# Sharing the pair normalisation between the scalar and vector engines, and alternating the order of the root and angle stages on the scalar engine

A Trainium2 kernel in raw Bass, reviewed for correctness before it was run.

## The reference

~~~python
import numpy as np
import jax
import jax.numpy as jnp
def _softmax(x, axis=-1):
    return jax.nn.softmax(x, axis=axis)
def _gelu(x):
    return jax.nn.gelu(x, approximate=True)
def _silu(x):
    return jax.nn.silu(x)
def _sigmoid(x):
    return jax.nn.sigmoid(x)
def _layernorm(x, axis=-1, eps=1e-5):
    m = jnp.mean(x, axis=axis, keepdims=True)
    v = jnp.var(x, axis=axis, keepdims=True)
    return (x - m) / jnp.sqrt(v + eps)
def _scatter_add(tgt, idx, src, axis=0):
    return tgt.at[idx].add(src)
def _segment_sum(src, seg, n):
    return jax.ops.segment_sum(src, seg, n)
kernel_name = 'mk_conv_preact_d2_conv_nchw32_f63137'
def setup_inputs(seed: int = 0):
    np.random.seed(seed)
    _w = jnp.asarray
    def _rec_inputs():
        import jax
        import jax.numpy as jnp
        _gk = jax.random.key(seed)
        x = 7.22e-05 + 1 * jax.random.normal(jax.random.fold_in(_gk, 1), (4, 32, 256, 256), jnp.float32)
        return x
    x = _rec_inputs()
    def _L0_conv_setup():
        import jax, jax.numpy as jnp
        import numpy as np
        PI = np.pi
        EPS_A = 0.0001
        def _frft_1d(x, a):
            a = jnp.clip(a, EPS_A, 2.0 - EPS_A)
            N = x.shape[-1]
            x = jnp.fft.ifftshift(x, axes=-1)
            alpha = a * PI / 2.0
            tan_a2 = jnp.tan(a * PI / 4.0)
            sin_a = jnp.sin(alpha)
            n = jnp.arange(N, dtype=jnp.float32) - N // 2
            c1 = jnp.exp(-1j * PI * n ** 2 * tan_a2 / N)
            c2 = jnp.exp(-1j * PI * n ** 2 / (N * sin_a))
            y = jnp.fft.ifft(jnp.fft.fft(x * c1, axis=-1) * c2, axis=-1)
            y = y * c1 / jnp.sqrt(jnp.abs(sin_a) + 1e-12)
            return jnp.fft.fftshift(y, axes=-1)
        def _frft2d(x, ax, ay):
            y = _frft_1d(x, ay)
            y = jnp.swapaxes(_frft_1d(jnp.swapaxes(y, -1, -2), ax), -1, -2)
            return y
        key = jax.random.key(seed)
        kx, = jax.random.split(key, 1)
        B, C, H, W = (4, 32, 256, 256)
        x = jax.random.normal(kx, (B, C, H, W), dtype=jnp.float32)
        alpha = jnp.float32(0.5)
        w = jnp.zeros((C, 2 * C), dtype=jnp.float32)
        w = w.at[jnp.arange(C), jnp.arange(C)].set(1.0)
        return {'x': x, 'alpha': alpha, 'w': w}
    _L0_conv_all = _L0_conv_setup()
    _L0_conv_in = {k: v for k, v in _L0_conv_all.items() if k in ('alpha', 'w', )}
    del _L0_conv_all
    def _L1_conv_setup():
        import jax, jax.numpy as jnp
        import numpy as np
        key = jax.random.key(seed)
        k1, k2 = jax.random.split(key)
        x = jax.random.normal(k1, (8, 32, 252, 252), dtype=jnp.float32)
        weight = jax.random.normal(k2, (32, 32, 5, 5), dtype=jnp.float32)
        return {'x': x, 'weight': weight}
    _L1_conv_all = _L1_conv_setup()
    _L1_conv_in = {k: v for k, v in _L1_conv_all.items() if k in ('weight', )}
    del _L1_conv_all
    return {
        "x": x,
        "L0_conv_alpha": _L0_conv_in["alpha"],
        "L0_conv_w": _L0_conv_in["w"],
        "L1_conv_weight": _L1_conv_in["weight"],
    }
def reference(x, L0_conv_alpha, L0_conv_w, L1_conv_weight):
    import jax
    import jax.numpy as jnp
    def _L0_conv_ref(x, alpha, w):
        import jax, jax.numpy as jnp
        import numpy as np
        PI = np.pi
        EPS_A = 0.0001
        def _frft_1d(x, a):
            a = jnp.clip(a, EPS_A, 2.0 - EPS_A)
            N = x.shape[-1]
            x = jnp.fft.ifftshift(x, axes=-1)
            alpha = a * PI / 2.0
            tan_a2 = jnp.tan(a * PI / 4.0)
            sin_a = jnp.sin(alpha)
            n = jnp.arange(N, dtype=jnp.float32) - N // 2
            c1 = jnp.exp(-1j * PI * n ** 2 * tan_a2 / N)
            c2 = jnp.exp(-1j * PI * n ** 2 / (N * sin_a))
            y = jnp.fft.ifft(jnp.fft.fft(x * c1, axis=-1) * c2, axis=-1)
            y = y * c1 / jnp.sqrt(jnp.abs(sin_a) + 1e-12)
            return jnp.fft.fftshift(y, axes=-1)
        def _frft2d(x, ax, ay):
            y = _frft_1d(x, ay)
            y = jnp.swapaxes(_frft_1d(jnp.swapaxes(y, -1, -2), ax), -1, -2)
            return y
        Xc = x.astype(jnp.complex64)
        Y = _frft2d(Xc, alpha, alpha)
        out = jnp.concatenate([jnp.abs(Y), jnp.angle(Y) / PI], axis=1)
        out = jnp.einsum('oc,bchw->bohw', w, out)
        return out.astype(x.dtype)
    def _L1_conv_ref(x, weight):
        import jax, jax.numpy as jnp
        import numpy as np
        k = weight.shape[-1]
        p = k // 2
        xp = jnp.pad(x, ((0, 0), (0, 0), (p, p), (p, p)), mode='reflect')
        H, W = (xp.shape[-2], xp.shape[-1])
        wp = jnp.zeros((weight.shape[0], weight.shape[1], H, W), dtype=x.dtype)
        wp = wp.at[:, :, :k, :k].set(weight)
        shift = -k // 2
        wp = jnp.roll(wp, shift=(shift, shift), axis=(-2, -1))
        x_fft = jnp.fft.fft2(xp)
        w_fft = jnp.fft.fft2(wp)
        out_fft = jnp.einsum('bihw,oihw->bohw', x_fft, w_fft)
        out = jnp.fft.ifft2(out_fft).real
        return out[:, :, p:-p, p:-p]
    def _gn(v, G=16, eps=1e-5):
        B_, C_, H_, W_ = v.shape
        g = v.reshape(B_, G, C_ // G, H_, W_)
        m = jnp.mean(g, axis=(2, 3, 4), keepdims=True)
        s = jnp.var(g, axis=(2, 3, 4), keepdims=True)
        return ((g - m) / jnp.sqrt(s + eps)).reshape(v.shape)
    def _ln_c(v, eps=1e-6):
        m = jnp.mean(v, axis=1, keepdims=True)
        s = jnp.var(v, axis=1, keepdims=True)
        return (v - m) / jnp.sqrt(s + eps)
    def _ln_t(v, eps=1e-5):
        m = jnp.mean(v, axis=-1, keepdims=True)
        s = jnp.var(v, axis=-1, keepdims=True)
        return (v - m) / jnp.sqrt(s + eps)
    def _to_tokens(v):
        B_, C_, H_, W_ = v.shape
        return v.reshape(B_, C_, H_ * W_).transpose(0, 2, 1)
    def _from_tokens(t, like):
        B_, C_, H_, W_ = like.shape
        return t.transpose(0, 2, 1).reshape(B_, C_, H_, W_)
    x = x + _L0_conv_ref(_gn(x), L0_conv_alpha, L0_conv_w)
    x = x + _L1_conv_ref(_gn(x), L1_conv_weight)
    return x
_drawn_inputs = setup_inputs
def setup_inputs(seed=0):
    import zlib
    import numpy as np
    out = dict(_drawn_inputs(seed))
    spreads = {}
    factors = {}
    for name, (base, spread) in spreads.items():
        noise = np.random.default_rng([zlib.crc32(name.encode()), seed]).standard_normal(out[name].shape)
        drawn = base * np.exp(spread * noise) if base else spread * noise
        out[name] = jnp.asarray(drawn.astype(out[name].dtype))
    for name, factor in factors.items():
        out[name] = (out[name] * factor).astype(out[name].dtype)
    return out
~~~

## The kernel before

This version passed the check below.

Parts that the change does not touch are left out, as marked.

~~~python
from contextlib import ExitStack
import numpy as np
import concourse.bass as bass
from concourse import mybir
P = 128
F32 = mybir.dt.float32
F16 = mybir.dt.float16
I32 = mybir.dt.int32
ALU = mybir.AluOpType
ACT = mybir.ActivationFunctionType
AX_X = mybir.AxisListType.X
PI = float(np.float32(np.pi))
PI_LOW = float(np.pi - np.float64(np.float32(np.pi)))
HALF_PI = float(np.float32(np.pi / 2))
HALF_PI_LOW = float(np.pi / 2 - np.float64(np.float32(np.pi / 2)))
TWO_PI_A = 6.28125
TWO_PI_B = float(np.float32(2 * np.pi - TWO_PI_A))
TWO_PI_C = float(np.float32(2 * np.pi - TWO_PI_A - np.float64(np.float32(2 * np.pi - TWO_PI_A))))
ROUND = 12582912.0
X_SCALE = 64.0
G_SCALE = 4096.0
EPS = 1e-5
def frft_conv_kernel(nc, x, alpha, grid_sq, dft_cos, dft_sin, mix_w, conv_w, tap, quad_mean, out, x1_dram):
    B, C, H, W = x.shape
    Q = P // C
    NPAIR = C // 2
    NB = H // P
    EW, OW = W // 2 + 1, W // 2 - 1
    NBLK = H // Q + 1
    NUNIT = NBLK // 2 + 1
    HALF = NUNIT // 2
    ROWS = (HALF * 2 * Q, HALF * 2 * Q + Q)
    RMAX = ROWS[1]
    EXT = H + 4
    WP = W + 4
    KT = 5
    NOUT = H // Q // 2
    AHEAD = 3
    LINKS1 = 10
    LINKS2 = 14
    CB = 5
    assert P == Q * C and NB == 2 and NBLK == 65 and NUNIT == 33 and NOUT == 2 * HALF
    with ExitStack() as ctx:
        def sb(name, shape, dt=F32):
            return ctx.enter_context(nc.sbuf_tensor(name, shape, dt))
        psum = ctx.enter_context(nc.psum_tensor("psum", [P, 8, 512], F32))
        arena = sb("arena", [P, 8 * RMAX * C // 2])
        Zflat = arena[:, :].bitcast(F16).rearrange("p (l n) -> p l n", l=8)
        Z = arena[:, :].bitcast(F16).rearrange("p (t k r c) -> p t k r c", t=2, k=4, c=C)
# ... lines 50 to 59 left out
        neg_mid = sb("neg_mid", [1, 2, EW], F16)
        mixw = sb("mixw", [P, 2, P])
        convw = sb("convw", [P, 2, 2, KT, P], F16)
        convw_raw = sb("convw_raw", [P, 2, KT, P])
        middle = sb("middle", [P, 2, P])
        tapm = sb("tapm", [P, 2, P])
        quadm = sb("quadm", [P, P])
        ones = sb("ones", [P, P])
        tiny = sb("tiny", [P, 1])
        raw = sb("raw", [P, 2, 2, NB, W])
        fold = sb("fold", [P, 2, 2, 2, NB, P])
        split = sb("split", [P, 4, 2, 2, 2, NB, P], F16)
        res = sb("res", [P, 4, 2, W])
        trf = sb("trf", [P, 4, 2, 2, W])
        odd = sb("odd", [P, 2, 2, 2 * OW])
        sq = sb("sq", [P, 2, 2, 2, W])
        mag = sb("mag", [P, 4, 2, W])
        ang = sb("ang", [P, 4, 2, W])
        stat_in = sb("stat_in", [P, 2, 2 * W])
        x1t = sb("x1t", [P, CB, WP])
        conv_in = sb("conv_in", [P, 2, 2, CB, WP], F16)
        outs = sb("outs", [P, 2, 2, W])
        ang_s = sb("ang_s", [P, 3, 3])
        sc = sb("sc", [P, 16])
        bst1 = sb("bst1", [P, C, 6])
        mv1 = sb("mv1", [P, NPAIR, 2])
        gn1 = sb("gn1", [P, 6, NPAIR])
        bst2 = sb("bst2", [P, NBLK, 6])
        gn2 = sb("gn2", [P, 16])
        wmax = sb("wmax", [P, 3])
        names = """primed consts_in first_in0 first_in1 parts_done gcol_hi gcol_lo gcol_ready setup_p setup_v setup_a setup_mm g_ready mid_in link raw_in0 raw_in1 norm_done raw_n raw_hi raw_lo
            s1_mm s1_free z_hi zmid_in s2_mm y_free odd_done sq_done sum_done r_done d_done rec_done u_done at_done
            sgn_done ang_done mix_mm x1_done st2_done res_in0 res_in1 res_in2 res_in3 x1_out0 x1_out1 x1_out2 x1_out3
            st_in0 st_in1 st1_done st1_v st1_p st1_a gn2_v gn2_p gn2_a w_in w_ready link1 link2
            xc_in xc_pad xc_n xc_hi xc_lo cv_mm cv_free cv_out0 cv_out1""".split()
        S = {n: ctx.enter_context(nc.semaphore(n)) for n in names}
        raw_in = [S["raw_in0"], S["raw_in1"]]
        res_in = [S[f"res_in{i}"] for i in range(4)]
        x1_out = [S[f"x1_out{i}"] for i in range(4)]
        st_in = [S["st_in0"], S["st_in1"]]
        first_in = [S["first_in0"], S["first_in1"]]
        cv_out = [S["cv_out0"], S["cv_out1"]]
        x_rows = x.rearrange("b c (k p) w -> b p c k w", p=P)
        x_stat = x.rearrange("b c (p r) w -> b p c (r w)", p=P)
        sums1 = psum[:, 5, 192:192 + 2 * NPAIR]
        sums1_sq = psum[:, 5, 224:224 + NPAIR]
        sums2 = psum[:, 5, 240:244]
        def rows_of(s, n):
            return psum[:, 2 * s:2 * s + 2, :].rearrange("p j (i r) -> p (j i) r", i=2)[:, :, 0:n]
        PRIME = {"raw_n": 2, "raw_lo": 2, "s1_free": 4, "y_free": 2, "cv_free": 2, "cv_out0": 64, "cv_out1": 64,
                 "st1_done": 2, "xc_lo": 1, "w_ready": 1, "x1_out0": 16, "x1_out1": 16, "x1_out2": 16, "x1_out3": 16}
        def wait(eng, name, n):
            eng.wait_ge(S[name], n + PRIME.get(name, 0))
        class Pair:
            def __init__(self, p, j, c, k):
                self.p, self.j, self.c, self.k = p, j, c, k
        def walk(eng, step, n, start, ahead):
            for u, pair in ((0, Pair(0, 0, 0, 0)), (1, Pair(1, 1, 0, 0)), (2, None)):
                start(u)
                step(u, u, pair)
            with eng.Fori(0, 3) as i:
# ... lines 121 to 126 left out
        class Half:
            def __init__(self, b, h, conv, stats):
# ... lines 129 to 133 left out
                self.rows = ROWS[h]
            def has(self, v):
                return not isinstance(v, int) or 0 <= v < self.n
            def blocks(self, v):
                return 1 if isinstance(v, int) and v == HALF else 2
            def next_chunk(self, pair):
# ... lines 140 to 160 left out
        GCOL = ((0, 0, EW), (3 * EW, 1, OW))
# ... lines 162 to 172 left out
        def _(sp):
            sp.dma_start(grid[:, 0, :], grid_sq).then_inc(S["consts_in"], 16)
            sp.dma_start(sc[:, 0:1], alpha.to_broadcast([P, 1])).then_inc(S["consts_in"], 16)
            sp.dma_start(dft[:, 0, :, :], dft_cos.rearrange("(k p) m -> p k m", p=P)).then_inc(S["consts_in"], 16)
            sp.dma_start(dft[:, 1, :, :], dft_sin.rearrange("(k p) m -> p k m", p=P)).then_inc(S["consts_in"], 16)
            sp.dma_start(mixw[:, :, :], mix_w).then_inc(S["consts_in"], 16)
            sp.dma_start(tapm[:, :, :], tap).then_inc(S["consts_in"], 16)
            sp.dma_start(quadm[:, :], quad_mean).then_inc(S["consts_in"], 16)
            sp.dma_start(convw_raw[:, :, :, :], conv_w).then_inc(S["w_in"], 16)
            def load_stats(b, p):
                wait(sp, "st1_done", b * C + 2 * p)
                for k in range(2):
                    sp.dma_start(stat_in[:, k, :], x_stat[bass.ds(b, 1), :, bass.ds(2 * p + k, 1), :]
                                 .rearrange("b p c n -> (b p) (c n)")).then_inc(st_in[k], 16)
            def load_raw(hf, g, k, free=False):
                if not free:
                    wait(sp, "raw_n", hf.pairs + g - 1)
                sp.dma_start(raw[:, k, :, :, :], x_rows[bass.ds(hf.b, 1), :, bass.ds(2 * g, 2), :, :]
                             .rearrange("b p c k w -> (b p) c k w")).then_inc(raw_in[k], 16)
            sp.wait_ge(S["primed"], 1)
            for g in range(C // 4):
                if g >= 2:
                    wait(sp, "st1_done", 4 * (g - 1))
                sp.dma_start(four_channels(g % 2), x_stat[0, :, 4 * g:4 * g + 4, :]).then_inc(first_in[g % 2], 16)
            sp.wait_ge(S["g_ready"], 2)
            sp.wait_ge(S["setup_p"], 1)
            for r, (t, im) in enumerate(((0, 0), (0, 0), (1, 0), (0, 1), (0, 1), (1, 1))):
                first = neg_mid[0:1, t, :] if im else Grow[0:1, t, 1, 0, 1:1 + EW]
                second = Grow[0:1, t, 1, 0 if im else 1, 1:1 + EW]
                sp.dma_start(Gmid[r:r + 1, 0:EW], first).then_inc(S["mid_in"], 16)
                sp.dma_start(Gmid[r:r + 1, EW:2 * EW], second).then_inc(S["mid_in"], 16)
            def load_res(hf, u, s):
                b, h = hf.b, hf.h
                per = 9 if s == 0 else 8
                wait(sp, f"x1_out{s}", b * (16 * per) + 64 * h + 4 * (u - s))
                for q in range(Q):
                    row = 8 * u + (q - 1 + 8 * HALF * h)
# ... lines 210 to 218 left out
            def load_chunk(cb, e):
                wait(sp, "xc_lo", cb * HALF + e)
                sp.dma_start(x1t[:, :, 1:1 + W], x1_dram[bass.ds(cb, 1), :, bass.ds(4 * e, CB), :]
                             .rearrange("b p j w -> (b p) j w")).then_inc(S["xc_in"], 16)
            def store_out(cb, p, k):
                wait(sp, "cv_free", cb * NOUT + p + 1)
                for q in range(Q):
                    sp.dma_start(out[bass.ds(cb, 1), :, bass.ds(8 * p + q, 2, step=4), :]
                                 .rearrange("b c r w -> (b c) r w"), outs[C * q:C * q + C, k, :, :])\
                      .then_inc(cv_out[k], 16)
            def start_conv(cb):
                for s in range(4):
                    wait(sp, f"x1_out{s}", (cb + 1) * (16 * (9 if s == 0 else 8)))
                load_chunk(cb, 0)
            def pre(hf):
# ... lines 234 to 238 left out
            def half(hf):
# ... lines 240 to 250 left out
                def step(u, s, pair):
# ... lines 252 to 258 left out
                    if hf.has(u - 3):
                        v, t, m = u - 3, (s + 1) % 4, hf.blocks(u - 3)
                        sp.wait_ge(S["x1_done"], hf.first + v + 1)
                        sp.dma_start(x1_dram[bass.ds(b, 1), :, bass.ds(2 * v + 2 * HALF * hf.h, m), :]
                                     .rearrange("b p j w -> (b p) j w"), res[:, t, 0:m, :]).then_inc(x1_out[t], 16)
# ... lines 264 to 268 left out
            def last():
# ... lines 270 to 276 left out
                for k in range(2):
                    wait(sp, f"cv_out{k}", B * HALF * 64)
            pre(Half(0, 0, False, True))
            for k in range(4):
# ... lines 281 to 283 left out
        def _(pool):
# ... lines 285 to 287 left out
            nc.gpsimd.memset(Zmid[:, :], 0.0)
            nc.gpsimd.memset(Gmid[:, :], 0.0).then_inc(S["setup_p"], 1)
            pool.wait_ge(S["gcol_hi"], 1)
            for j in range(2):
                part, hi, lo = gcol_part(j)
                ins = nc.gpsimd.tensor_tensor(lo, part, hi, ALU.subtract)
            ins.then_inc(S["gcol_lo"], 1)
            def pair_lo(hf, g, k):
                pool.wait_ge(S["raw_hi"], hf.pairs + g + 1)
                nc.gpsimd.tensor_tensor(split[:, k, 1], fold[:, k % 2], split[:, k, 0], ALU.subtract)\
                    .then_inc(S["raw_lo"], 1)
            def ahead(hf, k):
                if hf and k < 2:
# ... lines 301 to 305 left out
            def half(hf):
# ... lines 307 to 313 left out
                def step(u, s, pair):
                    if hf.has(u):
                        n = hf.blocks(u)
                        pool.wait_ge(S["sq_done"], hf.first + u + 1)
                        nc.gpsimd.tensor_tensor(sq[:, s % 2, 0, 0:n], sq[:, s % 2, 0, 0:n], sq[:, s % 2, 1, 0:n], ALU.add)\
                            .then_inc(S["sum_done"], 1)
                    if hf.has(u - 1):
                        v, t, m = u - 1, (s + 3) % 4, hf.blocks(u - 1)
                        pool.wait_ge(S["rec_done"], hf.first + v + 1)
                        nc.gpsimd.tensor_tensor(ang[:, t, 0:m], trf[:, t, 0:m, 0, :], sq[:, t % 2, 0, 0:m], ALU.mult)\
                            .then_inc(S["u_done"], 1)
                    if hf.has(u):
                        pool.wait_ge(S["r_done"], hf.first + u + 1)
                        nc.gpsimd.tensor_tensor(sq[:, s % 2, 0, 0:n], sq[:, s % 2, 1, 0:n], mag[:, s, 0:n], ALU.add)\
                            .then_inc(S["d_done"], 1)
# ... lines 329 to 341 left out
        @block.scalar
        def _(act):
            A = nc.scalar
            act.wait_ge(S["setup_v"], 1)
            A.activation(grid[:, 0, :], grid[:, 1, :], ACT.Sin).then_inc(S["setup_a"], 1)
            act.wait_ge(S["setup_v"], 2)
            A.activation(grid[:, 1, :], grid[:, 1, :], ACT.Sin).then_inc(S["setup_a"], 1)
            act.wait_ge(S["parts_done"], 1)
            for j in range(2):
                part, hi, lo = gcol_part(j)
                ins = A.copy(hi, part)
            ins.then_inc(S["gcol_hi"], 1)
            act.wait_ge(S["gcol_lo"], 1)
            for j in range(2):
                _, hi, lo = gcol_part(j)
                for im, to in zip((hi[:, 1, :], lo[:, 1, :]), minus_im(j)):
                    ins = A.activation(to, im, ACT.Copy, scale=-1.0)
            ins.then_inc(S["gcol_ready"], 1)
            def root_of_variance1(b):
                act.wait_ge(S["st1_v"], b * 3 + 3)
                A.activation(gn1[:, 3, :], gn1[:, 1, :], ACT.Sqrt).then_inc(S["st1_a"], 1)
            def root_of_variance2(cb):
                act.wait_ge(S["gn2_v"], cb * 4 + 3)
                A.activation(gn2[:, 5:6], gn2[:, 4:5], ACT.Sqrt).then_inc(S["gn2_a"], 1)
            def pair_hi(hf, g, k):
                wait(act, "raw_n", hf.pairs + g + 1)
                A.copy(split[:, k, 0], fold[:, k % 2]).then_inc(S["raw_hi"], 1)
            def normalise(hf, g, k):
                act.wait_ge(S["link1"], (hf.b + 1) * LINKS1)
                act.wait_ge(raw_in[k], (hf.pairs + g) * 8 + (16 - 8 * k))
                for c in range(2):
                    A.activation(raw[:, k, c], raw[:, k, c], ACT.Identity, bias=gn1[:, 5, bass.ds(g, 1)],
                                 scale=gn1[:, 4, bass.ds(g, 1)]).then_inc(S["norm_done"], 1)
            def chunk_hi(cb, e, k):
                act.wait_ge(S["xc_n"], cb * HALF + e + 1)
                A.copy(conv_in[:, k, 0], x1t[:, :, :]).then_inc(S["xc_hi"], 1)
            def rows_out(cb, p, k, before):
                act.wait_ge(S["cv_mm"], cb * NOUT + p + 1)
                wait(act, f"cv_out{k}", cb * (HALF * 64) + before * 64)
                A.activation(outs[:, k, :, :], psum[:, 6 + k, :].rearrange("p (j w) -> p j w", j=2),
                             ACT.Identity, bias=gn2[:, 8:9], scale=gn2[:, 9:10]).then_inc(S["cv_free"], 1)
            def ahead(hf, k):
                if hf and k == 0:
                    normalise(hf, 0, 0)
                    normalise(hf, 1, 1)
                    pair_hi(hf, 0, 0)
                if hf and k == 1:
                    pair_hi(hf, 1, 1)
                if hf and k == 2:
                    normalise(hf, 2, 0)
            def half(hf):
                def product_hi(c, s):
                    act.wait_ge(S["s1_mm"], hf.chans + c + 1)
                    A.activation(Z[:, 0, :, 0:hf.rows, bass.ds(c, 1)].rearrange("p k r c -> p k (r c)"),
                                 rows_of(s, hf.rows), ACT.Copy, scale=1.0 / G_SCALE).then_inc(S["z_hi"], 1)
                def pair(g, k):
                    for e in range(2):
                        product_hi(2 * g + e, (2 * k + e) % 4)
                    pair_hi(hf, g + AHEAD, (k + AHEAD) % 4)
                    if not isinstance(g, int) or g + AHEAD + 1 < NPAIR:
                        normalise(hf, g + (AHEAD + 1), (k + AHEAD + 1) % 2)
                pair_hi(hf, 2, 2)
                normalise(hf, 3, 1)
                turns = 1 if hf.h == 0 and hf.conv else 0
                for k in range(4 * turns):
                    pair(k, k)
                if turns:
                    root_of_variance2(hf.b - 1)
                with act.Fori(turns, NPAIR // 4 - 1) as i:
                    for k in range(4):
                        pair(4 * i + k, k)
                pair(NPAIR - 4, 0)
                if hf.h == 0 and hf.conv:
                    chunk_hi(hf.b - 1, 0, 0)
                for c in range(C - 2 * AHEAD, C):
                    product_hi(c, c % 4)
                def step(u, s, pair):
                    if hf.has(u):
                        n = hf.blocks(u)
                        act.wait_ge(S["s2_mm"], hf.first + u + 1)
                        k = 2 * (s % 2)
                        A.copy(odd[:, s % 2, 0:n, :], psum[:, k:k + n, 2 * EW:512])
                        A.copy(trf[:, s, 0:n, :, 0:EW:EW - 1], psum[:, k:k + n, 0:2 * EW]
                               .rearrange("p j (i w) -> p j i w", i=2)[:, :, :, 0:EW:EW - 1]).then_inc(S["odd_done"], 1)
                    if hf.has(u - 2):
                        v, t, m = u - 2, (s + 2) % 4, hf.blocks(u - 2)
                        act.wait_ge(S["u_done"], hf.first + v + 1)
                        A.activation(ang[:, t, 0:m], ang[:, t, 0:m], ACT.Arctan).then_inc(S["at_done"], 1)
                        A.activation(trf[:, t, 0:m, 1, :], trf[:, t, 0:m, 1, :], ACT.Sign).then_inc(S["sgn_done"], 1)
                    if hf.has(u):
                        wait(act, "y_free", hf.first + u + 1)
                        A.activation(sq[:, s % 2, 0, 0:n], trf[:, s, 0:n, 0, :], ACT.Square)
                        A.activation(sq[:, s % 2, 1, 0:n], trf[:, s, 0:n, 1, :], ACT.Square).then_inc(S["sq_done"], 1)
                        act.wait_ge(S["sum_done"], hf.first + u + 1)
                        A.activation(mag[:, s, 0:n], sq[:, s % 2, 0, 0:n], ACT.Sqrt, bias=tiny[:, 0:1])
                        A.activation(sq[:, s % 2, 1, 0:n], trf[:, s, 0:n, 1, :], ACT.Abs).then_inc(S["r_done"], 1)
                    e = hf.next_chunk(pair)
                    if e is not None:
                        chunk_hi(hf.b - 1, e, 1 - pair.k)
                    if pair is not None and hf.conv:
                        rows_out(hf.b - 1, pair.p + HALF * hf.h, pair.j, pair.c + HALF // 2 * hf.h)
                def start(k):
                    if k == 2 and hf.h == 1 and hf.stats:
                        root_of_variance1(hf.b + 1)
                walk(act, step, hf.n, start, lambda k: ahead(after(hf), k))
            def last():
                root_of_variance2(B - 1)
                chunk_hi(B - 1, 0, 0)
                with act.Fori(0, HALF // 2 - 1) as i:
                    for k in range(2):
                        chunk_hi(B - 1, 2 * i + (k + 1), 1 - k)
                        for e in range(2):
                            rows_out(B - 1, 4 * i + (2 * k + e), e, 2 * i + k)
                chunk_hi(B - 1, HALF - 1, 1)
                for k in range(4):
                    rows_out(B - 1, NOUT - 4 + k, k % 2, HALF - 2 + k // 2)
            root_of_variance1(0)
            for k in range(4):
                ahead(Half(0, 0, False, True), k)
            batches(act, half, last)
        @block.vector
        def _(dve):
            V = nc.vector
            chain = [0]
            def link(ins):
                chain[0] += 1
# ... lines 468 to 475 left out
            V.memset(tiny[:, :], 2.0 ** -60)
            dve.wait_ge(S["consts_in"], 16 * 7)
            a = sc[:, 1:2]
            link(V.tensor_scalar(a, sc[:, 0:1], float(np.float32(1e-4)), float(np.float32(2.0 - 1e-4)), ALU.max, ALU.min))
# ... lines 480 to 512 left out
            for part in (TWO_PI_A, TWO_PI_B, TWO_PI_C):
                link(V.scalar_tensor_tensor(th, kk, -part, th, ALU.mult, ALU.add))
            V.tensor_scalar(kk, th, 3.1415925, -3.1415925, ALU.min, ALU.max).then_inc(S["setup_v"], 1)
            dve.wait_ge(S["setup_a"], 1)
            dve.wait_ge(S["setup_v"], 1)
            link(V.scalar_tensor_tensor(kk, kk, -1.0, kk, ALU.mult, ALU.max))
            V.tensor_scalar(kk, kk, -1.0, HALF_PI, ALU.mult, ALU.add).then_inc(S["setup_v"], 1)
            dve.wait_ge(S["setup_a"], 2)
            sin_, cos_ = th, kk
            link(V.tensor_scalar(sc[:, 10:12], sin_[:, 2:4], -1.0, None, ALU.mult))
            for t in range(2):
                for k in range(2):
                    V.tensor_scalar(kern[:, t, k, 0:256], dft[:, t, k, :], cos_[:, 2 + k:3 + k], None, ALU.mult)
                    ins = V.tensor_scalar(kern[:, t, k, 256:512], dft[:, t, k, :], sc[:, 10 + k:11 + k], None, ALU.mult)
            ins.then_inc(S["g_ready"], 1)
            link(V.tensor_scalar(sc[:, 12:14], cos_[:, 0:2], G_SCALE / W, None, ALU.mult))
            link(V.tensor_scalar(sc[:, 14:16], sin_[:, 0:2], G_SCALE / W, None, ALU.mult))
# ... lines 530 to 534 left out
            V.scalar_tensor_tensor(wmax[:, 0:1], wmax[:, 2:3], -1.0, wmax[:, 0:1], ALU.mult, ALU.max)
            dve.wait_ge(S["setup_mm"], 1)
            rc, rs = cos_[:, 4:260], sin_[:, 4:260]
            work = [[part_tmp[:, 4 * j + n, :] for n in range(4)] + [parts[:, j, 0:256], parts[:, j, 256:512]]
# ... lines 539 to 554 left out
            for t0, t1, ur, ui, gr, gi in work:
                V.tensor_tensor(gr, gr, t1, ALU.add)
                ins = V.tensor_tensor(gi, gi, t0, ALU.subtract)
            ins.then_inc(S["parts_done"], 1)
            dve.wait_ge(S["parts_done"], 1)
            link(V.tensor_tensor(g_sum, parts[:, 0, :], parts[:, 1, :], ALU.add))
            rows = [full.rearrange("p (i n) -> p i n", i=2) for full in (g_sum, parts[:, 2, :])]
# ... lines 562 to 570 left out
            V.tensor_scalar(neg_mid[0:1, :, :], Grow[0:1, :, 1, 1, 1:1 + EW], -1.0, None, ALU.mult)\
                .then_inc(S["g_ready"], 1)
            first_stats(range(3, C // 4))
            def pair_stats(b, p):
                for k in range(2):
                    dve.wait_ge(st_in[k], (b - 1) * (16 * NPAIR) + 16 * p + 16)
                    V.bn_stats(bst1[:, bass.ds(2 * p + k, 1), :].rearrange("p c s -> p (c s)"), stat_in[:, k, :])\
                        .then_inc(S["st1_done"], 1)
            def link1(ins, b, n):
                ins.then_inc(S["link1"], 1)
                dve.wait_ge(S["link1"], b * LINKS1 + n)
            mean, var, w0, w1 = (gn1[:, n, :] for n in range(4))
            def spread1(b):
                dve.wait_ge(S["st1_done"], (b + 1) * C + PRIME["st1_done"])
                V.memset(gn1[:, 2:4, :], 0.0)
                for g in range(NPAIR):
                    ins = V.bn_aggr(mv1[:, g, :], bst1[:, 2 * g:2 * g + 2, :].rearrange("p c s -> p (c s)"))
                ins.then_inc(S["st1_v"], 1)
            def mean1(b):
                dve.wait_ge(S["st1_p"], b * 2 + 1)
                link1(V.tensor_copy(gn1[:, 0:2, :], sums1.rearrange("p (g s) -> p s g", s=2)), b, 1)
                link1(V.tensor_tensor(w0, mv1[:, :, 0], mean, ALU.subtract), b, 2)
                V.tensor_tensor(w0, w0, w0, ALU.mult).then_inc(S["st1_v"], 1)
            def scale1(b):
                dve.wait_ge(S["st1_p"], b * 2 + 2)
                dve.wait_ge(S["st1_v"], b * 3 + 2)
                V.scalar_tensor_tensor(var, sums1_sq, EPS, var, ALU.add, ALU.add)\
                    .then_inc(S["st1_v"], 1)
                dve.wait_ge(S["st1_a"], b + 1)
                dve.wait_ge(S["st1_v"], b * 3 + 3)
                link1(V.reciprocal(w0, w1), b, 3)
                link1(V.tensor_tensor(w0, w0, var, ALU.mult), b, 4)
                link1(V.tensor_tensor(w0, w0, w1, ALU.add), b, 5)
                link1(V.tensor_scalar(w0, w0, 0.5, None, ALU.mult), b, 6)
                link1(V.reciprocal(w0, w0), b, 7)
                link1(V.tensor_scalar(gn1[:, 4, :], w0, X_SCALE, None, ALU.mult), b, 8)
                link1(V.tensor_tensor(w0, mean, gn1[:, 4, :], ALU.mult), b, 9)
                V.tensor_scalar(gn1[:, 5, :], w0, -1.0, None, ALU.mult).then_inc(S["link1"], 1)
            spread1(0)
            mean1(0)
            scale1(0)
            def link2(ins, b, n):
                ins.then_inc(S["link2"], 1)
                dve.wait_ge(S["link2"], b * LINKS2 + n)
            def fold_pair(hf, g, k):
                wait(dve, "raw_lo", hf.pairs + g - 1)
                for c in range(2):
                    dve.wait_ge(S["norm_done"], 2 * hf.pairs + 2 * g + (c + 1))
                    a = raw[:, k, c]
                    V.tensor_tensor(fold[:, k, 0, c, :, 1:P], a[:, :, 1:P], a[:, :, W - 1:P:-1], ALU.add)
                    V.tensor_tensor(fold[:, k, 1, c, :, 1:P], a[:, :, 1:P], a[:, :, W - 1:P:-1], ALU.subtract)
                a = raw[:, k].rearrange("p c k w -> p (c k) w")
                e = fold[:, k].rearrange("p f c k w -> p f (c k) w")
                V.tensor_copy(e[:, :, :, 0].rearrange("p f n -> p n f"), a[:, :, 0:P + 1:P]).then_inc(S["raw_n"], 1)
            def ahead(hf, k):
                if hf and k in (0, 1, 3):
                    fold_pair(hf, k - k // 3, (0, 1, None, 0)[k])
            def normalise_x1(cb, e):
                dve.wait_ge(S["xc_in"], (cb * HALF + e + 1) * 16)
                V.tensor_scalar(x1t[:, :, 1:1 + W], x1t[:, :, 1:1 + W], gn2[:, 11:12], gn2[:, 12:13],
                                ALU.mult, ALU.add).then_inc(S["xc_pad"], 1)
                dve.wait_ge(S["xc_pad"], cb * HALF + e + 1)
                V.tensor_copy(x1t[:, :, 0:1], x1t[:, :, 2:3])
                V.tensor_copy(x1t[:, :, W + 1:W + 2], x1t[:, :, W - 1:W])
                V.tensor_copy(x1t[:, :, W + 2:W + 3], x1t[:, :, W - 2:W - 1])
                V.tensor_copy(x1t[:, :, W + 3:W + 4], x1t[:, :, 3:4]).then_inc(S["xc_n"], 1)
            def spread2(b):
                dve.wait_ge(S["st2_done"], (b + 1) * NBLK)
                link2(V.tensor_copy(bst2[0:C, 0, :], bst2[0:C, NBLK - 1, :]), b, 1)
                V.memset(gn2[:, 4:8], 0.0)
                V.bn_aggr(gn2[:, 0:2], bst2[:, 0:NBLK - 1, :].rearrange("p j s -> p (j s)")).then_inc(S["gn2_v"], 1)
            def mean2(b):
                dve.wait_ge(S["gn2_p"], b * 3 + 1)
                link2(V.tensor_copy(gn2[:, 2:4], sums2[:, 0:2]), b, 2)
                link2(V.tensor_tensor(gn2[:, 6:7], gn2[:, 0:1], gn2[:, 2:3], ALU.subtract), b, 3)
                V.tensor_tensor(gn2[:, 7:8], gn2[:, 6:7], gn2[:, 6:7], ALU.mult).then_inc(S["gn2_v"], 1)
            def var2(b):
                dve.wait_ge(S["gn2_p"], b * 3 + 2)
# ... lines 649 to 651 left out
            def scale2(b):
# ... lines 653 to 657 left out
                link2(V.tensor_scalar(gn2[:, 10:11], gn2[:, 6:7], 0.5, None, ALU.mult), b, 7)
                V.tensor_tensor(wmax[:, 1:2], wmax[:, 0:1], gn2[:, 10:11], ALU.add).then_inc(S["gn2_v"], 1)
                link2(V.reciprocal(gn2[:, 7:8], gn2[:, 10:11]), b, 8)
                link2(V.tensor_scalar(gn2[:, 11:12], gn2[:, 7:8], X_SCALE, None, ALU.mult), b, 9)
                link2(V.scalar_tensor_tensor(gn2[:, 12:13], gn2[:, 2:3], -1.0, gn2[:, 11:12], ALU.mult, ALU.mult), b, 10)
                V.scalar_tensor_tensor(convw_raw[:, :, 3, :], tapm[:, :, :], gn2[:, 10:11], middle[:, :, :],
                                       ALU.mult, ALU.add).then_inc(S["link2"], 1)
            def factor2(b):
                dve.wait_ge(S["gn2_p"], b * 3 + 3)
# ... lines 667 to 672 left out
            def weights(b):
                dve.wait_ge(S["link2"], (b + 1) * LINKS2)
                V.tensor_scalar(convw[:, 0], convw_raw[:, :, :, :], gn2[:, 14:15], None, ALU.mult)\
                    .then_inc(S["w_ready"], 1)
                wait(dve, "w_ready", b * 2 + 1)
                V.scalar_tensor_tensor(convw[:, 1], convw_raw[:, :, :, :], gn2[:, 14:15], convw[:, 0],
                                       ALU.mult, ALU.subtract).then_inc(S["w_ready"], 1)
            def half(hf):
# ... lines 681 to 707 left out
                def step(u, s, pair):
                    if hf.has(u):
                        n, k = hf.blocks(u), 2 * (s % 2)
                        dve.wait_ge(S["odd_done"], hf.first + u + 1)
                        ev = psum[:, k:k + n, 0:2 * EW].rearrange("p j (i w) -> p j i w", i=2)[:, :, :, 1:EW - 1]
                        od = odd[:, s % 2, 0:n, :].rearrange("p j (i w) -> p j i w", i=2)
                        V.tensor_tensor(trf[:, s, 0:n, :, 1:EW - 1], ev, od, ALU.add)
                        V.tensor_tensor(trf[:, s, 0:n, :, W - 1:EW - 1:-1], ev, od, ALU.subtract).then_inc(S["y_free"], 1)
                    if hf.has(u - 1):
                        v, t, m = u - 1, (s + 3) % 4, hf.blocks(u - 1)
                        d = sq[:, t % 2, 0, 0:m]
                        dve.wait_ge(S["d_done"], hf.first + v + 1)
                        V.reciprocal(d, d).then_inc(S["rec_done"], 1)
                    if hf.has(u - 2):
                        v, t, m = u - 2, (s + 2) % 4, hf.blocks(u - 2)
                        dve.wait_ge(S["sgn_done"], hf.first + v + 1)
                        V.scalar_tensor_tensor(ang[:, t, 0:m], ang[:, t, 0:m], float(np.pi / 4), trf[:, t, 0:m, 1, :],
                                               ALU.subtract, ALU.mult).then_inc(S["ang_done"], 1)
                    if hf.has(u - 3):
                        v, t, m = u - 3, (s + 1) % 4, hf.blocks(u - 3)
                        per = 9 if t == 0 else 8
                        dve.wait_ge(S["mix_mm"], hf.first + v + 1)
                        if isinstance(v, int):
                            dve.wait_ge(res_in[t], b * (64 * per) + 256 * hf.h + 64 * (v // 4 + 1))
                        else:
                            dve.wait_ge(res_in[t], b * (64 * per) + 256 * hf.h + 16 * v + (64 - 16 * t))
                        V.tensor_tensor(res[:, t, 0:m, :], psum[:, 4 + t % 2, 0:256 * m].rearrange("p (j w) -> p j w", j=m),
                                        res[:, t, 0:m, :], ALU.add).then_inc(S["x1_done"], 1)
                        dve.wait_ge(S["x1_done"], hf.first + v + 1)
                        for e in range(m):
                            V.bn_stats(bst2[:, bass.ds(2 * v + (e + 2 * HALF * hf.h), 1), :].rearrange("p c s -> p (c s)"),
# ... lines 739 to 759 left out
        def _(pe):
            T = nc.tensor
            pe.wait_ge(S["g_ready"], 1)
            for j, r, tables in ((0, 0, (0,)), (1, 0, (1,)), (2, 1, (0, 1))):
                terms = [(t, k) for t in tables for k in range(2)]
                for t, k in terms:
                    ins = T.matmul(psum[:, j, :], dft[:, t, k, P * r:P * r + P], kern[:, t, k, :],
                                   start=(t, k) == terms[0], stop=(t, k) == terms[-1])
            ins.then_inc(S["setup_mm"], 1)
            def sum1(b, n):
                pe.wait_ge(S["st1_v"], b * 3 + (n + 1))
# ... lines 771 to 773 left out
                else:
                    T.matmul(sums1_sq, ones[:, :], gn1[:, 2, :], start=True, stop=True).then_inc(S["st1_p"], 1)
            def sum2(cb, n):
                pe.wait_ge(S["gn2_v"], cb * 4 + (1, 2, 4)[n])
# ... lines 778 to 783 left out
            def conv_pair(cb, p, chunk, k, j):
                wait(pe, "cv_free", cb * NOUT + p - 1)
                wait(pe, "w_ready", cb * 2 + 2)
                wait(pe, "xc_lo", cb * HALF + chunk + 1)
                n = 0
                for kb in range(2):
# ... lines 790 to 796 left out
            def half(hf):
                b, R = hf.b, hf.rows
                first_row = ROWS[0] * hf.h
                def channel(c, k, e, sums=None):
                    s = (2 * k + e) % 4
                    wait(pe, "s1_free", hf.chans + c - 3)
                    first = not isinstance(hf.first, int) or hf.first > 0
                    if first and s == 0:
                        wait(pe, "y_free", hf.first)
                    if first and s == 2:
                        pe.wait_ge(S["x1_done"], hf.first)
                    if s == 3 and hf.conv:
                        wait(pe, "cv_free", (b - 1) * NOUT + HALF * hf.h)
# ... lines 810 to 883 left out
def kernel(**inputs):
# ... lines 885 to 888 left out
    B, C, H, W = x.shape
    Q = P // C
    w0 = np.asarray(inputs["L0_conv_w"])
    w1 = np.asarray(inputs["L1_conv_weight"])
    KT = w1.shape[-1]
# ... lines 894 to 911 left out
    grid_sq = np.concatenate([pos.reshape(2, P).T, frq.reshape(2, P).T, np.tile(pos, (P, 1))], axis=1).astype(np.float32)
# ... lines 913 to 919 left out
    args = [nc.dram_tensor(k, a.shape, f32, kind="ExternalInput").ap() for k, a in arrays.items()]
    args.append(nc.dram_tensor("out", x.shape, f32, kind="ExternalOutput").ap())
    args.append(nc.dram_tensor("x1_dram", (B, P, H // Q + 1, W), f32, kind="Internal").ap())
# ... lines 923 to 926 left out
~~~

## The change

The change takes load off the scalar engine in two places. Each channel pair's group-norm affine is split, so that channel 1 stays on the scalar engine while the vector engine normalises channel 0 inside `fold_pair`, tracked by a new semaphore `norm_own`. The arctangent work and the square-root work of a step become `angle` and `roots`. Their order alternates with the parity of `s`, so that neighbouring steps put like functions next to each other and the activation table is switched about half as often.

~~~diff
--- before.py
+++ after.py
@@ -86,9 +86,9 @@
         gn1 = sb("gn1", [P, 6, NPAIR])
         bst2 = sb("bst2", [P, NBLK, 6])
         gn2 = sb("gn2", [P, 16])
         wmax = sb("wmax", [P, 3])
-        names = """primed consts_in first_in0 first_in1 parts_done gcol_hi gcol_lo gcol_ready setup_p setup_v setup_a setup_mm g_ready mid_in link raw_in0 raw_in1 norm_done raw_n raw_hi raw_lo
+        names = """primed consts_in first_in0 first_in1 parts_done gcol_hi gcol_lo gcol_ready setup_p setup_v setup_a setup_mm g_ready mid_in link raw_in0 raw_in1 norm_own norm_done raw_n raw_hi raw_lo
             s1_mm s1_free z_hi zmid_in s2_mm y_free odd_done sq_done sum_done r_done d_done rec_done u_done at_done
             sgn_done ang_done mix_mm x1_done st2_done res_in0 res_in1 res_in2 res_in3 x1_out0 x1_out1 x1_out2 x1_out3
             st_in0 st_in1 st1_done st1_v st1_p st1_a gn2_v gn2_p gn2_a w_in w_ready link1 link2
             xc_in xc_pad xc_n xc_hi xc_lo cv_mm cv_free cv_out0 cv_out1""".split()
@@ -368,11 +368,10 @@
                 A.copy(split[:, k, 0], fold[:, k % 2]).then_inc(S["raw_hi"], 1)
             def normalise(hf, g, k):
                 act.wait_ge(S["link1"], (hf.b + 1) * LINKS1)
                 act.wait_ge(raw_in[k], (hf.pairs + g) * 8 + (16 - 8 * k))
-                for c in range(2):
-                    A.activation(raw[:, k, c], raw[:, k, c], ACT.Identity, bias=gn1[:, 5, bass.ds(g, 1)],
-                                 scale=gn1[:, 4, bass.ds(g, 1)]).then_inc(S["norm_done"], 1)
+                A.activation(raw[:, k, 1], raw[:, k, 1], ACT.Identity, bias=gn1[:, 5, bass.ds(g, 1)],
+                             scale=gn1[:, 4, bass.ds(g, 1)]).then_inc(S["norm_done"], 1)
             def chunk_hi(cb, e, k):
                 act.wait_ge(S["xc_n"], cb * HALF + e + 1)
                 A.copy(conv_in[:, k, 0], x1t[:, :, :]).then_inc(S["xc_hi"], 1)
             def rows_out(cb, p, k, before):
@@ -414,28 +413,33 @@
                 if hf.h == 0 and hf.conv:
                     chunk_hi(hf.b - 1, 0, 0)
                 for c in range(C - 2 * AHEAD, C):
                     product_hi(c, c % 4)
+                def angle(u, s):
+                    if hf.has(u - 2):
+                        v, t, m = u - 2, (s + 2) % 4, hf.blocks(u - 2)
+                        act.wait_ge(S["u_done"], hf.first + v + 1)
+                        A.activation(ang[:, t, 0:m], ang[:, t, 0:m], ACT.Arctan).then_inc(S["at_done"], 1)
+                        A.activation(trf[:, t, 0:m, 1, :], trf[:, t, 0:m, 1, :], ACT.Sign).then_inc(S["sgn_done"], 1)
+                def roots(u, s):
+                    if hf.has(u):
+                        n = hf.blocks(u)
+                        wait(act, "y_free", hf.first + u + 1)
+                        A.activation(sq[:, s % 2, 0, 0:n], trf[:, s, 0:n, 0, :], ACT.Square)
+                        A.activation(sq[:, s % 2, 1, 0:n], trf[:, s, 0:n, 1, :], ACT.Square).then_inc(S["sq_done"], 1)
+                        act.wait_ge(S["sum_done"], hf.first + u + 1)
+                        A.activation(mag[:, s, 0:n], sq[:, s % 2, 0, 0:n], ACT.Sqrt, bias=tiny[:, 0:1])
+                        A.activation(sq[:, s % 2, 1, 0:n], trf[:, s, 0:n, 1, :], ACT.Abs).then_inc(S["r_done"], 1)
                 def step(u, s, pair):
                     if hf.has(u):
                         n = hf.blocks(u)
                         act.wait_ge(S["s2_mm"], hf.first + u + 1)
                         k = 2 * (s % 2)
                         A.copy(odd[:, s % 2, 0:n, :], psum[:, k:k + n, 2 * EW:512])
                         A.copy(trf[:, s, 0:n, :, 0:EW:EW - 1], psum[:, k:k + n, 0:2 * EW]
                                .rearrange("p j (i w) -> p j i w", i=2)[:, :, :, 0:EW:EW - 1]).then_inc(S["odd_done"], 1)
-                    if hf.has(u - 2):
-                        v, t, m = u - 2, (s + 2) % 4, hf.blocks(u - 2)
-                        act.wait_ge(S["u_done"], hf.first + v + 1)
-                        A.activation(ang[:, t, 0:m], ang[:, t, 0:m], ACT.Arctan).then_inc(S["at_done"], 1)
-                        A.activation(trf[:, t, 0:m, 1, :], trf[:, t, 0:m, 1, :], ACT.Sign).then_inc(S["sgn_done"], 1)
-                    if hf.has(u):
-                        wait(act, "y_free", hf.first + u + 1)
-                        A.activation(sq[:, s % 2, 0, 0:n], trf[:, s, 0:n, 0, :], ACT.Square)
-                        A.activation(sq[:, s % 2, 1, 0:n], trf[:, s, 0:n, 1, :], ACT.Square).then_inc(S["sq_done"], 1)
-                        act.wait_ge(S["sum_done"], hf.first + u + 1)
-                        A.activation(mag[:, s, 0:n], sq[:, s % 2, 0, 0:n], ACT.Sqrt, bias=tiny[:, 0:1])
-                        A.activation(sq[:, s % 2, 1, 0:n], trf[:, s, 0:n, 1, :], ACT.Abs).then_inc(S["r_done"], 1)
+                    for part in ((angle, roots) if s % 2 else (roots, angle)):
+                        part(u, s)
                     e = hf.next_chunk(pair)
                     if e is not None:
                         chunk_hi(hf.b - 1, e, 1 - pair.k)
                     if pair is not None and hf.conv:
@@ -612,11 +616,15 @@
             def link2(ins, b, n):
                 ins.then_inc(S["link2"], 1)
                 dve.wait_ge(S["link2"], b * LINKS2 + n)
             def fold_pair(hf, g, k):
+                dve.wait_ge(S["link1"], (hf.b + 1) * LINKS1)
+                dve.wait_ge(raw_in[k], (hf.pairs + g) * 8 + (16 - 8 * k))
+                V.tensor_scalar(raw[:, k, 0], raw[:, k, 0], gn1[:, 4, bass.ds(g, 1)], gn1[:, 5, bass.ds(g, 1)],
+                                ALU.mult, ALU.add).then_inc(S["norm_own"], 1)
                 wait(dve, "raw_lo", hf.pairs + g - 1)
                 for c in range(2):
-                    dve.wait_ge(S["norm_done"], 2 * hf.pairs + 2 * g + (c + 1))
+                    dve.wait_ge(S["norm_done" if c else "norm_own"], hf.pairs + g + 1)
                     a = raw[:, k, c]
                     V.tensor_tensor(fold[:, k, 0, c, :, 1:P], a[:, :, 1:P], a[:, :, W - 1:P:-1], ALU.add)
                     V.tensor_tensor(fold[:, k, 1, c, :, 1:P], a[:, :, 1:P], a[:, :, W - 1:P:-1], ALU.subtract)
                 a = raw[:, k].rearrange("p c k w -> p (c k) w")
~~~

## The check

The check is the build for the chip, then a run in the instruction-level simulator with its race detector on. The run must end, and the outputs must be finite and agree with the reference within bounds. The ways it can end:

A. it passes
B. a data race: two accesses to the same memory (SBUF, PSUM or DRAM) that nothing orders, a PSUM bank conflict among them
C. a semaphore race: a wait that different increments can meet, or an increment or clear that is not ordered with a wait and can change what the wait sees
D. deadlock or hang: instructions wait on each other for ever, whether the build finds the cycle, the simulator stops, or the run times out
E. NaN or inf turns up in an output or on the way
F. wrong values: finite, but they differ from the reference by more than the check allows
G. a read of memory that was never written or still holds another tile's data, or an access out of bounds
H. the build refuses the kernel: no space, an operand or instruction that the hardware rules do not allow, or a check of the builder such as low-precision accumulation
I. the chip stops the program with an error

## The review, before the run

**Normalisation split**

- **Load to DVE.** `fold_pair` now waits on `raw_in[k]` at `(hf.pairs + g) * 8 + (16 - 8 * k)`. That gives 16 for g=0,k=0, 16 for g=1,k=1 and 32 for g=2,k=0, one full DMA increment per load. The next load into the slot waits for `raw_n` of pair g-2, so no later increment can satisfy the wait early.
- **Affine coefficients.** `gn1` is guarded by `link1` at `(hf.b + 1) * LINKS1`. Before the change DVE depended on the same value through ACT and `norm_done`, so `scale1` already precedes the fold in DVE order and no new cycle appears.
- **Counts.** `norm_own` and `norm_done` each rise once per pair, and both waits ask for `hf.pairs + g + 1`. `ahead` on DVE folds pairs 0, 1, 2 in order.
- **Same-engine read after write.** The in-place `tensor_scalar` on `raw[:, k, 0]` is followed by a wait on `norm_own`.
- **Slot reuse.** ACT touches only `raw[:, k, 1]` and DVE only `raw[:, k, 0]` until `norm_done`. `raw_n` comes after both, so the reload is safe.
- **Operands and numerics.** Two fp32 `[P, 1]` scalars with mult then add match the form in `normalise_x1`. The dynamic `bass.ds(g, 1)` index was already used on ACT. One extra rounding is harmless.

**Reordered ACT step**

Deadlock: `roots(u)` needs `y_free` of u. DVE gives that after its step u-1, which of `angle`'s signals needs only `sgn_done` of u-3, and ACT produced that one step earlier. No cycle.

`mag[:, s]`: its old reader is the mix of u-4. DVE's step u-1 waits for that mix before `y_free` of u, so it is safe.

`sq[:, s % 2, 1]`: its last reader is GpSimd's add that raises `d_done` for u-2. DVE waits for that in step u-1, before `y_free` of u, so it is safe.

`sq[:, s % 2, 0]` deserves the least trust. It has two slots, so block u reuses the slot of block u-2. The life of the u-2 value is:

1. GpSimd writes the denominator and raises `d_done`.
2. DVE inverts it in step u-1 and raises `rec_done`.
3. GpSimd, in its step u-1, reads it in `tensor_tensor(ang[:, t, 0:m], trf[:, t, 0:m, 0, :], sq[:, t % 2, 0, 0:m], ALU.mult)` and raises `u_done`.

The next writer is ACT's `A.activation(sq[:, s % 2, 0, 0:n], ..., ACT.Square)` in step u. In the old order ACT first executed `act.wait_ge(S["u_done"], hf.first + v + 1)` with v = u-2. That wait guarded Arctan's input and also protected the slot.

With even `s` the order is now `(roots, angle)`, so Square is issued before that wait.

Take the first half, u=2, s=2, slot 0. Before Square, ACT has waited for these:
- `s2_mm` for block 2.
- `y_free` for block 2. It implies DVE's reciprocal of block 0 was issued, but not that GpSimd consumed it.
- `sum_done` for block 1. GpSimd raises it in step 1 before the multiply that reads slot 0.

`d_done` for block 1 comes after that multiply, but DVE waits for it only after raising `y_free` for block 2. A PE path through `ang_done` for block 0 would need `sgn_done` from ACT's own `angle(2)`, which is now later. The first half has `conv` False, so no `xc_lo` or `cv_mm` chain helps.

Nothing therefore orders GpSimd's read of `sq[:, 0, 0]` against ACT's overwrite. The engines run independently unless a semaphore links them (the Trainium skill, "Trainium Architecture — The Big Picture"). DVE's add and subtract before `y_free` may let the read finish first in simulated time, so values could still come out right. A race detector that follows semaphore order should report the pair anyway. Odd `s` keeps the wait first, so slot 1 is safe. The pattern recurs at every even u from 2 on.

The repair is to wait for `u_done` of u-2 before the first Square, or to give `sq` more slots.

Chances: A 7%, B 85%, C 2%, D 2%, E 0.5%, F 1.5%, G 0.5%, H 1%, I 0.5%.

Forecast: B

## The result

The version failed with a data race.

~~~text
RaceCondition: Single-core race (core 0)
WRITE(sq) without proper synchronization with prior op READ(sq) which is Pool instruction #29, but this WRITE is only synchronized with Pool instructions through #28.
Prior Instruction I-3588 :  PL TensorTensor wait:S[rec_done]>=1 out=[dt.float32@ang_set:[[2048, 128], [1, 512]]] in=[dt.float32@trf_set:[[4096, 128], [512, 2], [1, 256]], dt.float32@sq_set:[[2048, 128], [1, 512]]] op=AluOpType.mult  update:S[u_done]++1
Current Instruction I-4661 : ACT Activation wait:S[y_free]>=5 out=[dt.float32@sq_set:[[2048, 128], [1, 512]]] in=[dt.float32@trf_set+2048:[[4096, 128], [512, 2], [1, 256]], 0, 1, 0] func=ActivationFunctionType.Square 
~~~

## The repair

A later version passed the same check. Against the failing version:

~~~diff
--- before.py
+++ after.py
@@ -417,18 +417,20 @@
                 def angle(u, s):
                     if hf.has(u - 2):
                         v, t, m = u - 2, (s + 2) % 4, hf.blocks(u - 2)
                         act.wait_ge(S["u_done"], hf.first + v + 1)
                         A.activation(ang[:, t, 0:m], ang[:, t, 0:m], ACT.Arctan).then_inc(S["at_done"], 1)
                         A.activation(trf[:, t, 0:m, 1, :], trf[:, t, 0:m, 1, :], ACT.Sign).then_inc(S["sgn_done"], 1)
                 def roots(u, s):
                     if hf.has(u):
                         n = hf.blocks(u)
+                        if hf.has(u - 2):
+                            act.wait_ge(S["u_done"], hf.first + u - 1)
                         wait(act, "y_free", hf.first + u + 1)
                         A.activation(sq[:, s % 2, 0, 0:n], trf[:, s, 0:n, 0, :], ACT.Square)
                         A.activation(sq[:, s % 2, 1, 0:n], trf[:, s, 0:n, 1, :], ACT.Square).then_inc(S["sq_done"], 1)
                         act.wait_ge(S["sum_done"], hf.first + u + 1)
                         A.activation(mag[:, s, 0:n], sq[:, s % 2, 0, 0:n], ACT.Sqrt, bias=tiny[:, 0:1])
                         A.activation(sq[:, s % 2, 1, 0:n], trf[:, s, 0:n, 1, :], ACT.Abs).then_inc(S["r_done"], 1)
                 def step(u, s, pair):
                     if hf.has(u):
                         n = hf.blocks(u)
~~~

## Why

**The fault.** `sq` has two slots, chosen by `s % 2`, so block u reuses the slot of block u-2. The component `sq[:, s % 2, 0]` is a relay. ACT writes the squared real part and GpSimd adds the squared imaginary part. Later GpSimd puts the denominator there and DVE inverts it. GpSimd reads it last in `tensor_tensor(ang[:, t, 0:m], trf[:, t, 0:m, 0, :], sq[:, t % 2, 0, 0:m], ALU.mult)`, which raises `u_done`.

Before the change, each ACT step that had a block u-2 ran `act.wait_ge(S["u_done"], hf.first + v + 1)` with v = u-2 ahead of its Square. That wait was written for Arctan's input, but it also kept Square off a slot still being read. The new line `for part in ((angle, roots) if s % 2 else (roots, angle)):` puts `roots` first when `s` is even, so Square goes out before the wait.

**Matching the message.**
- The prior instruction waits for `rec_done` at 1. That is `hf.first + v + 1` with first 0 and v = 0, so it is the multiply of block 0 in the first half.
- The current instruction waits for `y_free` at 5. `PRIME` adds 2, so `hf.first + u + 1` is 3 and u = 2. Its input is `trf_set+2048`. A `trf` slot holds 2 × 2 × 256 = 1024 elements, so this is slot 2.
- Its output is `sq_set` at offset 0, the component the multiply reads.

**Why #28 and not #29.** In step 1, `angle` has no block to handle and `roots(1, 1)` makes ACT wait for `sum_done` of block 1. In GpSimd's step 1 that add comes immediately before the multiply of block 0, with no other instruction printed between them. The add fits #28 and the multiply #29.

`y_free` of block 2 adds nothing. DVE raises it after its step 1, where it inverted block 0, but DVE had not waited for GpSimd to consume the result. DVE waits for `d_done` of block 1, which GpSimd raises after the multiply, only after it has raised `y_free` of block 2.

**The repair.** It adds `act.wait_ge(S["u_done"], hf.first + u - 1)` in front of the first Square, when `hf.has(u - 2)` holds. The value is that of block u-2; for u = 2 it is 1, the increment of the racing multiply. This orders the write after the last read, so it is a cure and does not merely quiet the checker.

For odd `s` the wait is redundant, since `angle` has already made it. It closes no cycle. `u_done` of u-2 needs `rec_done` of u-2, then `d_done` of u-2, then ACT's `roots` of step u-2. GpSimd's step u-1 also needs `sq_done` of u-1, which ACT gave in its own step u-1. The later version passed.

**What had no part.** The repair leaves the normalisation split, `norm_own` and the new waits in `fold_pair` as they were. The alternating order stays too.

**Not settled.** The message printed reports one pair. Whether later even blocks raced as well, in particular in halves where `hf.conv` adds further semaphore chains, is not shown. Whether the overwrite ever beat the read in simulated time is not shown either.

## On a chip

Yes, it could do harm: nothing holds ACT's Square until GpSimd has read the slot, so a late GpSimd would multiply by squares instead of reciprocals and produce wrong angles. This rests on the code and on the Trainium skill, "Trainium Architecture — The Big Picture", which says the engines run in parallel and are ordered only through semaphores; no chip run is shown. With the reference's `w`, which is zero for every angle channel, finite wrong angles should not reach the output, so a comparison of values might never reveal it.

## The review in hindsight

The review named the fault, the trip and the repair. The deciding step was to ask what else the moved wait had guarded: "That wait guarded Arctan's input and also protected the slot." It then listed what ACT had waited for before Square at u=2, and placed `sum_done` of block 1 just before the multiply in GpSimd's order. That is the message's #28 against #29.

One sentence goes further than its evidence: "The pattern recurs at every even u from 2 on." The trace was worked for the first half, where `conv` is False. Halves with convolution add `xc_lo` and `cv_mm` chains that were not followed, and the message printed reports only the pair at u=2 of the first half.

The review also says values could come out right on account of timing. It did not note that the reference gives every angle channel a weight of zero, which is a stronger reason why a value check could miss this fault.

## What to carry to other kernels

When work is reordered on one engine, list every buffer that each moved wait protects, not only the operand of the instruction next to it. A wait written for one stage's input can also be the only thing that keeps a later stage off a double-buffered slot. For each write into a reused slot, find the last reader on each other engine and check that the writer has waited on a semaphore raised by that reader's completion or by an instruction that is itself ordered after that completion; an earlier signal from that engine does not cover it. Do this for each parity when the order alternates.
